# A change to a kernel

A Trainium2 kernel in raw Bass. Each change is traced through the code before it is run; then its result is given, and at the end why.

## The inputs

From the reference program:

~~~python
kernel_name = 'mk_seq_postln_d1_jaxref_r8_ed8a14'
~~~

The reference program's inputs, by name, type and shape:

~~~text
L0_attn_hidden_states: float32 [2, 1024, 512]
L0_attn_Wq: float32 [4096, 512]
L0_attn_Wk: float32 [1024, 512]
L0_attn_Wv: float32 [1024, 512]
L0_attn_Wo: float32 [512, 4096]
L0_ffn_W_base: float32 [512, 512]
L0_ffn_b_base: float32 [512]
L0_ffn_W_router: float32 [8, 512]
L0_ffn_b_router: float32 [8]
L0_ffn_lora_A: float32 [8, 512, 16]
L0_ffn_lora_B: float32 [8, 16, 512]
~~~

## The kernel

This version passes the check below. Parts that the changes do not touch are left out, as marked.

~~~python
from contextlib import ExitStack
import concourse.bass as bass
from concourse import mybir
from concourse.alu_op_type import AluOpType as ALU
ACT = mybir.ActivationFunctionType
AX = mybir.AxisListType
F32 = mybir.dt.float32
F32R = mybir.dt.float32r
BF16 = mybir.dt.bfloat16
P = 128
HEADS_PER_KV = 4
EPS = 1e-5
# ... lines 13 to 25 left out
def attention_ffn(nc, xT, x, wqT, wkvT, woT, loraB, b_base, b_router, cosT, sinT, ranks, out):
    B, S, E = x.shape
    KV = woT.shape[0]
    H = HEADS_PER_KV
    D = wkvT.shape[2] // 2
    C = E // P
    T = S // P
    TV = T - 1
    KEYS = TV * P
    R = loraB.shape[0]
    NEXP = b_router.shape[0]
    RANK = R // NEXP
    HP = H * P
# ... lines 39 to 41 left out
    with ctx:
        def sb(name, shape, dt=F32):
            return ctx.enter_context(nc.sbuf_tensor(name, shape, dt))
        def sem(name):
            return ctx.enter_context(nc.semaphore(name))
        x_hi = sb("x_hi", [P, C, S], F32R)
        x_lo = sb("x_lo", [P, C, S], F32R)
# ... lines 49 to 51 left out
        k_next = sb("k_next", [P, S])
# ... lines 53 to 57 left out
        q_lo = sb("q_lo", [P, 2, H, 2 * P], F32R)
# ... lines 59 to 61 left out
        oT_hi = sb("oT_hi", [P, HP], F32R)
        oT_lo = sb("oT_lo", [P, HP], F32R)
        wq_hi = sb("wq_hi", [P, C, HP], F32R)
        wq_lo = sb("wq_lo", [P, C, HP], F32R)
        wkv_hi = sb("wkv_hi", [P, C, 2 * D], F32R)
        wkv_lo = sb("wkv_lo", [P, C, 2 * D], F32R)
        wo_hi = sb("wo_hi", [P, H, E], F32R)
        wo_lo = sb("wo_lo", [P, H, E], F32R)
        lb_hi = sb("lb_hi", [P, E], F32R)
        lb_lo = sb("lb_lo", [P, E], F32R)
        stage = [sb(f"stage{i}", [P, 2 * HP]) for i in range(2)]
        rope_a = sb("rope_a", [P, 2 * 2 * P])
        rope_s = sb("rope_s", [P, 2 * 2 * P])
# ... lines 75 to 83 left out
        h_sb = sb("h_sb", [P, T, R + NEXP])
        bb = sb("bb", [P, E])
        small = sb("small", [P, 3 * T + 2 * NEXP + 4])
        stats = sb("stats", [P, T, 6])
        mv = sb("mv", [P, T, 2])
# ... lines 89 to 93 left out
        z = sb("z", [P, T, NEXP])
        zs = sb("zs", [P, T, NEXP])
        zc = sb("zc", [P, T, NEXP])
        zk = sb("zk", [P, T, NEXP])
        zt = sb("zt", [P, T, NEXP])
        wts = sb("wts", [P, T, NEXP])
        kz, tau, rk = (small[:, i * T:(i + 1) * T] for i in range(3))
        br = small[:, 3 * T:3 * T + NEXP]
        rank = small[:, 3 * T + NEXP:3 * T + 2 * NEXP]
        eps = small[:, 3 * T + 2 * NEXP:3 * T + 2 * NEXP + 1]
        ps_s = ctx.enter_context(nc.psum_tensor("ps_s", [P, 2, 1024], F32))
# ... lines 105 to 113 stand in the diff
        stage_in = [sem("stage_in0"), sem("stage_in1")]
        stage1_free = sem("stage1_free")
        wkv_split, wq_split, wo_split = sem("wkv_split"), sem("wq_split"), sem("wo_split")
        lb_split = sem("lb_split")
        w_hi_done = sem("w_hi_done")
        xh_done = sem("xh_done")
        xl_done = sem("xl_done")
        proj_ready = sem("proj_ready")
        half_swapped = sem("half_swapped")
        rope_cos, rope_swapped, rope_sin, rope_sum = (sem("rope_cos"), sem("rope_swapped"), sem("rope_sin"), sem("rope_sum"))
        q_hi_done, q_split = sem("q_hi_done"), sem("q_split")
        k_hi_done, k_split = sem("k_hi_done"), sem("k_split")
        v_proj, vT_copied, v_turned, v_copied = sem("v_proj"), sem("vT_copied"), sem("v_turned"), sem("v_copied")
# ... lines 127 to 135 left out
        pT_hi_done, pT_split = sem("pT_hi_done"), sem("pT_split")
        o_ready = sem("o_ready")
        oT_hi_done, oT_split = sem("oT_hi_done"), sem("oT_split")
# ... lines 139 to 144 stand in the diff
        f_biased = sem("f_biased")
        f_gated, f_gT, f_gT_hi, f_gT_lo = sem("f_gated"), sem("f_gT"), sem("f_gT_hi"), sem("f_gT_lo")
        f_out, f_sum, f_stat2, f_std2, f_rstd2, f_done = (sem("f_out"), sem("f_sum"), sem("f_stat2"), sem("f_std2"), sem("f_rstd2"), sem("f_done"))
        stored = sem("stored")
        def rope_slot(g, what, last):
            order = []
            for gg in range(T):
                if not last or gg <= 4:
                    order.append((gg, "q"))
                if not last and gg in (1, 2):
# ... lines 155 to 160 stand in the diff
        def counts(eng, b, kv):
            n = b * KV + kv
            held = {k: eng.snap(n * k) for k in (1, 2, 5, 8, 10, T * H, T * TV)}
            held["nb"] = eng.snap(n + b)
            def after(dn):
                def at(k, c):
                    return held[k] + ((dn if k == "nb" else dn * k) + c)
                return at
            return after
        def wait_apart(eng, s, count):
            eng.wait_ge(s, count)
            eng.sem_inc(waits_passed, 1)
        def tiles_of_batch(eng, b, tile):
            after = counts(eng, b, 0)
            tile(0, after(0), last=False, first=True)
            with eng.Fori(0, KV - 1) as kv:
                after = counts(eng, b, kv)
# ... lines 178 to 180 left out
            after = counts(eng, b, KV - 1)
# ... lines 182 to 186 left out
        def _(sp):
            sp.dma_start(cos_sb[:], cosT).then_inc(consts_in, 16)
            sp.dma_start(sin_sb[:], sinT).then_inc(consts_in, 16)
            sp.dma_start(rank, ranks.rearrange("(a n) -> a n", a=1).broadcast_to([P, NEXP])).then_inc(consts_in, 16)
            sp.dma_start(br, b_router.rearrange("(a n) -> a n", a=1).broadcast_to([P, NEXP])).then_inc(consts_in, 16)
            sp.dma_start(bb[:], b_base.rearrange("(a n) -> a n", a=1).broadcast_to([P, E])).then_inc(consts_in, 16)
            def load(i, src):
# ... lines 194 to 208 stand in the diff
                    sp.wait_ge(wq_split, nb + 1)
                    load(0, of_group(wkvT, kv + 1))
                    sp.wait_ge(stage1_free, n2b + 1)
                    load(1, of_group(woT, kv)[:, 0:2])
                    sp.wait_ge(wkv_split, nb + 2)
                    load(0, of_group(woT, kv)[:, 2:4])
                    sp.wait_ge(stage1_free, n2b + 2)
                    load(1, of_group(wqT, kv + 1)[:, 0:2])
                    sp.wait_ge(wo_split, b * KV + kv + 1)
# ... lines 218 to 228 stand in the diff
            nc.gpsimd.memset(mask_mid[:], 0.0).then_inc(built, 1)
            nc.gpsimd.memset(mask_end[:], 0.0).then_inc(built, 1)
            nc.gpsimd.memset(eps, EPS).then_inc(built, 1)
            pool.wait_ge(built, 4)
            nc.gpsimd.affine_select(out=ident[:], in_=ident[:], compare_op=ALU.not_equal, fill=1.0, base=0,
                                    pattern=[[-1, P]], channel_multiplier=1).then_inc(built, 1)
            for m, end in ((mask_mid, KEYS), (mask_end, KEYS + P)):
                nc.gpsimd.affine_select(out=m[:, 0:P], in_=m[:, 0:P], compare_op=ALU.is_ge, fill=MASKED, base=0,
                                        pattern=[[1, P]], channel_multiplier=-1).then_inc(built, 1)
                nc.gpsimd.affine_select(out=m[:, end - P:end], in_=m[:, end - P:end], compare_op=ALU.is_ge,
                                        fill=MASKED, base=0, pattern=[[-1, P]],
                                        channel_multiplier=1).then_inc(built, 1)
            def split(i, loaded, hi, lo, width, hi_count):
                wait_apart(pool, stage_in[i], loaded)
                src = stage[i][:, 0:width]
                nc.gpsimd.tensor_scalar(hi, src, 1.0, 1.0, ALU.mult, ALU.mult).then_inc(w_hi_done, 1)
                pool.wait_ge(w_hi_done, hi_count)
                return nc.gpsimd.tensor_tensor(lo, src, hi.bitcast(F32), ALU.subtract)
            def chunks(t, a=0, z_=C):
                return t[:, a:z_].rearrange("p c n -> p (c n)")
            def norm(at, dn, j, h):
# ... lines 250 to 260 stand in the diff
                split(0, in0 + 16, chunks(wkv_hi), chunks(wkv_lo), 2 * HP, hi0 + 1).then_inc(wkv_split, 1)
                split(1, in1 + 16, chunks(wq_hi, 0, 2), chunks(wq_lo, 0, 2), 2 * HP, hi0 + 2)\
                    .then_inc(stage1_free, 1)
                split(0, in0 + 32, chunks(wq_hi, 2, 4), chunks(wq_lo, 2, 4), 2 * HP, hi0 + 3)\
# ... lines 265 to 275 stand in the diff
                def tile(g, at, last, first=False):
                    dn, j = following(g)
                    if g == 0:
                        pool.wait_ge(v_proj, at(2, 2))
                        split(0, at(2, 0) * 16 + at(1, 0) * 16 + b2_16 + 16 * 3, chunks(wkv_hi), chunks(wkv_lo),
                              2 * HP, at(5, 4) + b4).then_inc(wkv_split, 1)
                    if not last and g in (2, 3):
                        times_sin(at, rope_slot(g - 1, "k", last), (g - 2) * 512, 512, 1)
                    if not (last and g == T - 1):
                        for h in range(H):
                            norm(at, dn, j, h)
                    if not last or g <= 4:
                        times_sin(at, rope_slot(g, "q", last), ((g + 3) // 2) % 4 * 2 * P, 2 * P, 2)
# ... lines 289 to 295 left out
                    if g == 4:
                        pool.wait_ge(proj_ready, at(10, rope_slot(4, "q", last) + 1))
                        split(1, at(2, 3) * 16 + b2_16, chunks(wq_hi, 0, 2), chunks(wq_lo, 0, 2), 2 * HP,
                              at(5, 7) + b4).then_inc(stage1_free, 1)
                        split(0, at(2, 0) * 16 + at(1, 0) * 16 + b2_16 + 16 * 5, chunks(wq_hi, 2, 4),
                              chunks(wq_lo, 2, 4), 2 * HP, at(5, 8) + b4).then_inc(wq_split, 1)
                tiles_of_batch(pool, b, tile)
                split(1, (b + 1) * (16 * (2 * KV + 2)), lb_hi[:], lb_lo[:], E, (b + 1) * (5 * KV + 4))\
                    .then_inc(lb_split, 1)
# ... lines 305 to 311 stand in the diff
                nc.tensor.matmul(out_, a_hi, b_hi, start=first, stop=False)
                nc.tensor.matmul(out_, a_hi, b_lo, start=False, stop=False)
                return nc.tensor.matmul(out_, a_lo, b_hi, start=False, stop=last)
            def project_q(bank, pair, half):
                t0 = pair * 2 * P
                for hh in range(2):
                    h = 2 * half + hh
                    for c in range(C):
                        mm = three(bank[:, hh * 2 * P:(hh + 1) * 2 * P], wq_hi[:, c, h * P:(h + 1) * P],
                                   wq_lo[:, c, h * P:(h + 1) * P], x_hi[:, c, t0:t0 + 2 * P],
                                   x_lo[:, c, t0:t0 + 2 * P], c == 0, c == C - 1)
                mm.then_inc(proj_ready, 1)
            def project_kv(bank, which, half):
                w, t0 = which * D, half * 512
                for c in range(C):
                    mm = three(bank, wkv_hi[:, c, w:w + D], wkv_lo[:, c, w:w + D], x_hi[:, c, t0:t0 + 512],
                               x_lo[:, c, t0:t0 + 512], c == 0, c == C - 1)
                mm.then_inc(v_proj if which else proj_ready, 1)
            def turn_v(bank):
                for k in range(4):
                    mm = nc.tensor.transpose(bank[:, k * P:(k + 1) * P], vT[:, k * P:(k + 1) * P], ident[:])
                mm.then_inc(v_turned, 1)
            def scores(at, dn, j, h, fresh=False):
                if j % 2 == 0 and h % 2 == 0:
                    pe.wait_ge(q_split, at(8, dn * 8 + j + h // 2 + 1))
                if not (fresh and h < 2):
                    pe.wait_ge(masked, at(T * H, dn * T * H + j * H + h - 1))
                slot, off = h % 2, (j % 2) * P
                for part, (col, kb, cnt) in enumerate(score_chunks(j, T)[1]):
                    if h == 0 and j == 0:
                        pe.wait_ge(k_split, at(2, 2 * dn + part + 1))
                    mm = three(ps_s[:, slot, col:col + cnt * P],
                               q_hi[:, (j // 2) % 2, h, off:off + P], q_lo[:, (j // 2) % 2, h, off:off + P],
                               k_hi[:, kb * P:(kb + cnt) * P], k_lo[:, kb * P:(kb + cnt) * P], True, True)
                mm.then_inc(s_ready, 1)
            def turn_p(at, g, t):
                if t == 0:
                    pe.wait_ge(normed, at(T * H, (g + 1) * H))
                k = g * TV + t
                pe.wait_ge(pT_split, at(T * TV, k - 1 + CREDIT))
                for h in range(H):
                    mm = nc.tensor.transpose(ps_t[:, k % 2, h * P:(h + 1) * P], p[:, g % 2, h, t * P:(t + 1) * P],
                                             ident[:])
                mm.then_inc(pT_ready, 1)
            def times_v(at, g, t, first=False):
# ... lines 357 to 361 left out
                pe.wait_ge(pT_split, at(T * TV, k + 1 + CREDIT))
                mm = three(ps_o[:], v_hi[:, j, :], v_lo[:, j, :], pT_hi[:, k % 2, :], pT_lo[:, k % 2, :],
                           t == 0, t == TV - 1)
                if t == TV - 1:
                    mm.then_inc(o_ready, 1)
                elif g == T - 1 and t == 3:
                    mm.then_inc(v_used, 1)
            def times_wo(at, g):
# ... lines 370 to 372 left out
                for h in range(H):
                    mm = three(ps_m[:], oT_hi[:, h * P:(h + 1) * P], oT_lo[:, h * P:(h + 1) * P],
                               wo_hi[:, h, :], wo_lo[:, h, :], h == 0, h == H - 1)
                mm.then_inc(wo_ready, 1)
            def projections_read(at, g, last):
                if g == 0:
                    pe.wait_ge(rope_swapped, at(10, 5))
                elif last and g >= 6:
                    pe.wait_ge(y_added, at(8, g - 1))
                elif not last and g in (2, 3):
                    pe.wait_ge(rope_swapped, at(10, rope_slot(g - 1, "k", last) + 1))
# ... lines 384 to 387 left out
                else:
                    pe.wait_ge(rope_swapped, at(10, rope_slot(g - 1, "q", last) + 1))
            def tile(g, at, last, first=False):
# ... lines 391 to 410 left out
                if not last or g <= 4:
                    if g == 5:
                        pe.wait_ge(wq_split, at("nb", 2))
                    if not first:
                        pe.wait_ge(y_added, at(8, g))
                    project_q(ps_m[:], ((g + 3) // 2) % 4, (g + 1) % 2)
# ... lines 417 to 421 left out
                if not last and 1 <= g <= 6:
                    pe.wait_ge(rope_swapped, at(10, rope_slot(g, "q", last) + 1))
                    if g == 1:
                        pe.wait_ge(wkv_split, at("nb", 2))
                    if g in (1, 2):
                        project_kv(ps_m[:], 0, g - 1)
                    elif g in (3, 5):
                        project_kv(ps_m[:], 1, (g - 3) // 2)
                    else:
                        pe.wait_ge(vT_copied, at(2, 3 if g == 4 else 4))
                        turn_v(ps_m[:])
                times_v(at, g, 6)
# ... lines 434 to 460 stand in the diff
                times_wo(atL, 0)
                def turn_y(i):
                    pe.wait_ge(f_norm, b * T + i + 1)
                    if i == 0:
                        pe.wait_ge(pT_split, atL(T * TV, CREDIT))
                    if i >= 2:
                        pe.wait_ge(f_lo, b * T + i - 1)
                    for c in range(C):
                        mm = nc.tensor.transpose(ps_t[:, i % 2, c * P:(c + 1) * P], y[:, i, c * P:(c + 1) * P],
                                                 ident[:])
                    mm.then_inc(f_turned, 1)
                def down(i):
                    pe.wait_ge(f_lo, b * T + i + 1)
                    if i == 0:
                        pe.wait_ge(wkv_split, (b + 1) * (KV + 1))
                        pe.wait_ge(y_added, atL(8, 0))
                    if i >= 2:
                        pe.wait_ge(f_copied, b * T + i - 1)
                    bank = (ps_m, ps_o)[i % 2]
                    for c in range(C):
                        mm = three(bank[:, 0:2 * D], x_hi[:, c, i * P:(i + 1) * P], x_lo[:, c, i * P:(i + 1) * P],
                                   wkv_hi[:, c, :], wkv_lo[:, c, :], c == 0, c == C - 1)
                    mm.then_inc(f_h, 1)
# ... lines 484 to 486 left out
                    down(i)
                    if i + 2 < T:
                        turn_y(i + 2)
# ... lines 490 to 499 stand in the diff
                    if i < 2:
                        pe.wait_ge(f_lo, b * T + T)
                    else:
                        pe.wait_ge(f_gT_lo, b * T + i - 1)
                    nc.tensor.transpose(ps_t[:, i % 2, 0:P], gated[:, i % 2, :], ident[:]).then_inc(f_gT, 1)
                def up(i):
                    pe.wait_ge(f_gT_lo, b * T + i + 1)
# ... lines 507 to 535 stand in the diff
                    nc.scalar.copy(k_hi[:, 0:K_CUT], k_next[:, 0:K_CUT]).then_inc(k_hi_done, 1)
                else:
                    nc.scalar.copy(k_hi[:, K_CUT:S], k_next[:, K_CUT:S])
                    nc.scalar.copy(k_hi[:, S:S + P], k_next[:, 0:P]).then_inc(k_hi_done, 1)
            def v_high(half):
                nc.scalar.copy(v_hi[:, 4 * half:4 * half + 4, :], v_next[:, 4 * half:4 * half + 4, :])\
                    .then_inc(v_hi_done, 1)
            def copy_vT(at, dn, half, bank):
                act.wait_ge(v_proj, at(2, 2 * dn + half + 1))
                if dn or half:
                    act.wait_ge(v_turned, at(2, 2 * dn + half))
                nc.scalar.copy(vT[:], bank).then_inc(vT_copied, 1)
            def copy_v(at, dn, half, bank):
# ... lines 549 to 551 left out
                nc.scalar.copy(v_next[:, 4 * half:4 * half + 4, :].rearrange("p k d -> p (k d)"), bank)\
                    .then_inc(v_copied, 1)
            def exp(at, dn, j, h):
                act.wait_ge(negated, at(T * H, dn * T * H + j * H + h + 1))
                nc.scalar.activation(p[:, j % 2, h, :], p[:, j % 2, h, :], ACT.Exp, bias=neg_max[:, j % 2, h:h + 1],
                                     scale=SCALE, accum_out=row_sum[:, j % 2, h:h + 1]).then_inc(exp_done, 1)
            def p_high(at, g, t):
                k = g * TV + t
                act.wait_ge(pT_ready, at(T * TV, k + 1))
                nc.scalar.copy(pT_hi[:, k % 2, :], ps_t[:, k % 2, :]).then_inc(pT_hi_done, 1)
            def tile(g, at, last, first=False):
# ... lines 563 to 589 left out
                if not last:
                    if g == 6:
                        act.wait_ge(s_ready, at(T * H, T * H))
# ... lines 593 to 599 left out
                nc.scalar.copy(oT_hi[:], ps_o[:]).then_inc(oT_hi_done, 1)
# ... lines 601 to 603 left out
            with act.Fori(0, B) as b:
                at0 = counts(act, b, 0)(0)
                for c in range(C):
                    act.wait_ge(xt_in[c], b * 16 + 16)
# ... lines 608 to 630 stand in the diff
                def h_copy(i):
                    act.wait_ge(f_h, b * T + i + 1)
                    nc.scalar.copy(h_sb[:, i, :], (ps_m, ps_o)[i % 2][:, 0:R + NEXP]).then_inc(f_copied, 1)
                for i in range(T):
                    act.wait_ge(f_turned, b * T + i + 1)
                    nc.scalar.copy(x_hi[:, :, i * P:(i + 1) * P],
                                   ps_t[:, i % 2, :].rearrange("p (c t) -> p c t", c=C)).then_inc(f_hi, 1)
                    if i >= 1:
                        h_copy(i - 1)
                h_copy(T - 1)
                def std_2(i):
# ... lines 642 to 647 stand in the diff
                        act.wait_ge(f_out, b * T + i - 1)
# ... lines 649 to 678 stand in the diff
                dve.wait_ge(k_hi_done, at(2, 2 * dn + part + 1))
                a, z_ = (0, K_CUT) if part == 0 else (K_CUT, S)
                if part:
                    nc.vector.tensor_tensor(k_lo[:, S:S + P], k_next[:, 0:P], k_hi[:, S:S + P].bitcast(F32),
                                            ALU.subtract)
                nc.vector.tensor_tensor(k_lo[:, a:z_], k_next[:, a:z_], k_hi[:, a:z_].bitcast(F32), ALU.subtract)\
                    .then_inc(k_split, 1)
            def v_low(at, dn, half):
                dve.wait_ge(v_hi_done, at(2, 2 * dn + half + 1))
                sl = (slice(None), slice(4 * half, 4 * half + 4), slice(None))
                nc.vector.tensor_tensor(v_lo[sl], v_next[sl], v_hi[sl].bitcast(F32), ALU.subtract)\
                    .then_inc(v_split, 1)
            def mask_max(at, dn, j, h):
                start = score_chunks(j, T)[0]
                mask = mask_end[:, 0:KEYS] if j == 0 else mask_end[:, P:KEYS + P] if j == T - 1 else mask_mid[:]
                u = dn * T * H + j * H + h
                wait_apart(dve, s_ready, at(T * H, u + 1))
                nc.vector.tensor_tensor_reduce(p[:, j % 2, h, :], ps_s[:, h % 2, start:start + KEYS], mask, 1.0,
                                               MASKED, ALU.add, ALU.max,
                                               row_max[:, j % 2, h:h + 1]).then_inc(masked, 1)
                dve.wait_ge(masked, at(T * H, u + 1))
                nc.vector.tensor_scalar(neg_max[:, j % 2, h:h + 1], row_max[:, j % 2, h:h + 1], -SCALE, None,
                                        ALU.mult).then_inc(negated, 1)
            def invert(at, dn, j, h):
                dve.wait_ge(exp_done, at(T * H, dn * T * H + j * H + h + 1))
                nc.vector.reciprocal(row_inv[:, j % 2, h:h + 1], row_sum[:, j % 2, h:h + 1]).then_inc(inverted, 1)
            def p_low(at, g, t):
                k = g * TV + t
                dve.wait_ge(pT_hi_done, at(T * TV, k + 1))
                nc.vector.tensor_tensor(pT_lo[:, k % 2, :], ps_t[:, k % 2, :], pT_hi[:, k % 2, :].bitcast(F32),
                                        ALU.subtract).then_inc(pT_split, 1)
            def add_y(at, g):
                i = (g - 1) % T
                dve.wait_ge(wo_ready, at(8, g))
                nc.vector.tensor_tensor(y[:, i, :], ps_m[:], y[:, i, :], ALU.add).then_inc(y_added, 1)
            def tile(g, at, last, first=False):
# ... lines 715 to 719 left out
                if keys:
                    rk_ = rope_slot(g - 1, "k", last)
                    times_cos(at, rk_, 3 + g, ps_m[:], (g - 2) * 512, 512, 1)
                if more:
                    mask_max(at, dn, j, 0)
                p_low(at, g, 2)
                if more:
                    mask_max(at, dn, j, 1)
                    invert(at, dn, j, 0)
                if keys:
# ... lines 730 to 735 stand in the diff
                    invert(at, dn, j, 1)
                p_low(at, g, 4)
                if more:
                    mask_max(at, dn, j, 3)
                    invert(at, dn, j, 2)
                q = not last or g <= 4
                pair, half = ((g + 3) // 2) % 4, (g + 1) % 2
                if q:
                    r = rope_slot(g, "q", last)
                    times_cos(at, r, 3 + g, ps_m[:], pair * 2 * P, 2 * P, 2)
                if more:
                    invert(at, dn, j, 3)
                p_low(at, g, 5)
                p_low(at, g, 6)
                if q:
                    rotated(at, r, rope_a[:])
# ... lines 752 to 757 left out
                        v_low(at, 1, 0)
                dve.wait_ge(oT_hi_done, at(8, g + 1))
                nc.vector.tensor_tensor(oT_lo[:], ps_o[:], oT_hi[:].bitcast(F32), ALU.subtract)\
# ... lines 761 to 778 stand in the diff
                    nc.vector.tensor_scalar(y[:, i, :], y[:, i, :], mv[:, i, 0:1], rstd[:, i:i + 1], ALU.subtract,
                                            ALU.mult).then_inc(f_norm, 1)
                normalise(0)
                normalise(1)
                for i in range(T):
# ... lines 784 to 787 left out
                    nc.vector.tensor_tensor(x_lo[s], ps_t[:, i % 2, :].rearrange("p (c t) -> p c t", c=C),
                                            x_hi[s].bitcast(F32), ALU.subtract).then_inc(f_lo, 1)
                def each(v):
                    return v.unsqueeze(1).broadcast_to([P, T, NEXP])
                def per_tile(v):
                    return v.unsqueeze(2).broadcast_to([P, T, NEXP])
                dve.wait_ge(f_copied, b * T + T)
                step(nc.vector.tensor_tensor(z[:], h_sb[:, :, R:R + NEXP], each(br), ALU.add))
                for i in range(T):
                    ins = nc.vector.max(zs[:, i, :], z[:, i, :])
                step(ins)
                step(nc.vector.tensor_copy(zc[:, :, 0:1], zs[:, :, 0:1]))
# ... lines 800 to 804 left out
                step(nc.vector.tensor_reduce(kz, zt[:], AX.X, ALU.add))
                step(nc.vector.tensor_tensor(zt[:], each(rank), per_tile(kz), ALU.is_equal))
                step(nc.vector.tensor_tensor(zt[:], zt[:], zc[:], ALU.mult))
                nc.vector.reciprocal(rk, kz)
                step(nc.vector.tensor_reduce(tau, zt[:], AX.X, ALU.add))
                step(nc.vector.scalar_tensor_tensor(tau, tau, -1.0, rk, ALU.add, ALU.mult))
                step(nc.vector.tensor_tensor(wts[:], z[:], per_tile(tau), ALU.subtract))
                step(nc.vector.tensor_scalar(wts[:], wts[:], 0.0, None, ALU.max))
                assert links[0] == LINKS, links
                def gate(i):
                    if i >= 2:
                        dve.wait_ge(f_gT, b * T + i - 1)
                    nc.vector.tensor_tensor(gated[:, i % 2, :].rearrange("p (e r) -> p e r", e=NEXP),
                                            h_sb[:, i, 0:R].rearrange("p (e r) -> p e r", e=NEXP),
                                            wts[:, i, :].unsqueeze(2).broadcast_to([P, NEXP, RANK]),
                                            ALU.mult).then_inc(f_gated, 1)
                def gated_low(i):
                    dve.wait_ge(f_gT_hi, b * T + i + 1)
                    s = slice((i % 2) * P, (i % 2 + 1) * P)
                    nc.vector.tensor_tensor(oT_lo[:, s], ps_t[:, i % 2, 0:P], oT_hi[:, s].bitcast(F32),
                                            ALU.subtract).then_inc(f_gT_lo, 1)
# ... lines 826 to 832 stand in the diff
                    wait_apart(dve, f_stats, b * T + i + 1)
                    nc.vector.bn_aggr(mv2[:, i, :], stats[:, i, :]).then_inc(f_stat2, 1)
                def finish(i):
# ... lines 836 to 838 left out
                    nc.vector.tensor_scalar(y[:, i, :], y[:, i, :], mv2[:, i, 0:1], rstd2[:, i:i + 1],
                                            ALU.subtract, ALU.mult).then_inc(f_done, 1)
# ... lines 841 to 843 left out
                for i in range(T):
                    if i + 1 < T:
                        gated_low(i + 1)
                    if i + 2 < T:
                        gate(i + 2)
                    add(i)
# ... lines 850 to 857 stand in the diff
                for c in range(C):
                    dve.wait_ge(xh_done, b * C + c + 1)
# ... lines 860 to 891 stand in the diff
            for k, a in ins.items()]
    out = nc.dram_tensor("out", out_shape, F32, kind="ExternalOutput").ap()
    attention_ffn(nc, *args, out)
def kernel(**inputs):
# ... lines 896 to 900 left out
    B, S, E = x.shape
    D, KV = 128, wk.shape[0] // 128
    turned = lambda w: w.reshape(KV, w.shape[0] // KV, E).transpose(0, 2, 1)
    lora_a = a["L0_ffn_lora_A"]
    NEXP, _, RANK = lora_a.shape
    down = np.zeros((1, E, 2 * D), np.float32)
    down[0, :, 0:NEXP * RANK] = lora_a.transpose(1, 0, 2).reshape(E, NEXP * RANK)
    down[0, :, NEXP * RANK:NEXP * RANK + NEXP] = a["L0_ffn_W_router"].T
    exponent = (np.arange(0, D, 2, dtype=np.float32) / np.float32(D)).astype(np.float32)
    power = np.power(10000.0, exponent.astype(np.float64)).astype(np.float32)
    inverse = (np.float32(1.0) / power).astype(np.float32)
    angle = (np.arange(S, dtype=np.float32)[None, :] * inverse[:, None]).astype(np.float64)
    cos, sin = np.cos(angle).astype(np.float32), np.sin(angle).astype(np.float32)
    ins = {
# ... lines 915 to 926 left out
    ins = {k: np.ascontiguousarray(v) for k, v in ins.items()}
# ... lines 928 to 931 left out
~~~

## The check

Each version is built for the chip and then run in the instruction-level simulator with its race detector on. The run must end, and the outputs must be finite and agree with the reference within bounds. A version can fail by a data race, a semaphore race, a deadlock, NaN or inf, wrong values, a read of memory that it has not written, or a refusal by the build. The simulator fills memory that was never written with NaN and refuses most reads of bytes that still belong to an earlier tile. The race detector takes semaphore waits and drains, with what follows from them, as order. Queue order serves between TensorE's matmuls and transposes, except in the row-tile case below; on another engine it does not order a compute instruction's write after an earlier compute instruction's read, whatever the distance. It also counts as data races, when nothing orders them, two engines on one PSUM bank and 32-partition quadrant, reads included; two matmuls from different row tiles of one tiling mode into one bank and quadrant; and two Pool instructions in which different Q7 cores both read or both write the same 16 partitions, the cores being counted from each operand's start partition. A wait on an engine's compute instruction covers its earlier compute instructions. Most reads of SBUF or PSUM bytes last written under another tensor's name are refused, padding included.

## Change 1, to the kernel above

~~~diff
--- before.py
+++ after.py
@@ -105,9 +105,15 @@
         ps_t = ctx.enter_context(nc.psum_tensor("ps_t", [P, 2, 512], F32))
         ps_o = ctx.enter_context(nc.psum_tensor("ps_o", [P, 512], F32))
         ps_m = ctx.enter_context(nc.psum_tensor("ps_m", [P, 512], F32))
-        x_raw = p[:, :, :, :].rearrange("p a h k -> p (a h k)")
+        p_flat = p[:, :, :, :].rearrange("p a h k -> p (a h k)")
+        x_raw = p_flat[:, 0:C * S]
+        first_q = [p_flat[:, C * S + i * 4 * P:C * S + (i + 1) * 4 * P] for i in range(6)]
+        assert C * S + 6 * 4 * P <= 2 * H * KEYS
+        first_rope = [(k_next[:, 0:512], rope_s[:]), (k_next[:, 512:1024], rope_a[:])] \
+            + [(first_q[2 * i], first_q[2 * i + 1]) for i in range(3)]
         consts_in = sem("consts_in")
         waits_passed = sem("waits_passed")
+        opened = sem("opened")
         built = sem("built")
         xt_in = [sem(f"xt_in{c}") for c in range(C)]
         y_in = sem("y_in")
@@ -139,6 +145,7 @@
         wo_ready = sem("wo_ready")
         y_added = sem("y_added")
         chain = sem("chain")
+        f_stat1 = sem("f_stat1")
         f_stat, f_std, f_rstd, f_norm = sem("f_stat"), sem("f_std"), sem("f_rstd"), sem("f_norm")
         f_turned, f_hi, f_lo, f_h, f_copied = (sem("f_turned"), sem("f_hi"), sem("f_lo"), sem("f_h"), sem("f_copied"))
         f_stats = sem("f_stats")
@@ -155,6 +162,8 @@
                     order.append((gg, "k"))
             return 5 + order.index((g, what))
         K_CUT = 5 * P
+        def ffn_bank(i):
+            return ps_s[:, i % 2, i // 2 % 2 * E:(i // 2 % 2 + 1) * E]
         CREDIT = 2
         gated = vT[:, 0:2 * P].rearrange("p (a n) -> p a n", a=2)
         block = ctx.enter_context(nc.Block())
@@ -194,15 +203,18 @@
                 sp.dma_start(stage[i][:].rearrange("p (c n) -> p c n", c=src.shape[1]), src).then_inc(stage_in[i], 16)
             def of_group(w, kv):
                 return w[bass.ds(kv, 1)].rearrange("a (c p) n -> p (a c) n", p=P)
+            sp.sem_inc(stored, 1)
             with sp.Fori(0, B) as b:
+                sp.wait_ge(opened, b + 1)
+                load(0, of_group(wkvT, 0))
                 for c in range(C):
                     sp.dma_start(x_raw[:, c * S:(c + 1) * S],
                                  xT[bass.ds(b, 1), c * P:(c + 1) * P, :].rearrange("a p s -> (a p) s"))\
                         .then_inc(xt_in[c], 16)
-                load(0, of_group(wkvT, 0))
                 load(1, of_group(wqT, 0)[:, 0:2])
                 sp.wait_ge(wkv_split, b * (KV + 1) + 1)
                 load(0, of_group(wqT, 0)[:, 2:4])
+                sp.wait_ge(stored, b * (16 * T) + 1)
                 sp.dma_start(y[:], x[bass.ds(b, 1)].rearrange("a (t p) e -> p (a t) e", p=P)).then_inc(y_in, 16)
                 with sp.Fori(0, KV) as kv:
                     nb, n2b = b * (KV + 1) + kv, b * (2 * KV + 1) + kv * 2
@@ -218,11 +230,7 @@
                     load(0, of_group(wqT, kv + 1)[:, 2:4])
                 sp.wait_ge(stage1_free, (b + 1) * (2 * KV + 1))
                 sp.dma_start(stage[1][:, 0:E], loraB).then_inc(stage_in[1], 16)
-                for i in range(T):
-                    sp.wait_ge(f_done, b * T + i + 1)
-                    sp.dma_start(out[bass.ds(b, 1), i * P:(i + 1) * P, :].rearrange("a s e -> (a s) e"),
-                                 y[:, i, :]).then_inc(stored, 16)
-                wait_apart(sp, stored, (b + 1) * (16 * T))
+            sp.wait_ge(stored, B * 16 * T + 1)
         @block.gpsimd
         def _(pool):
             nc.gpsimd.memset(ident[:], 0.0).then_inc(built, 1)
@@ -250,11 +258,12 @@
                 wait_apart(pool, inverted, at(T * H, dn * T * H + j * H + h + 1))
                 nc.gpsimd.tensor_scalar(p[:, j % 2, h, :], p[:, j % 2, h, :], row_inv[:, j % 2, h:h + 1], 1.0,
                                         ALU.mult, ALU.mult).then_inc(normed, 1)
-            def times_sin(at, r, t0, tokens, heads):
+            def times_sin(at, r, t0, tokens, heads, swapped=rope_s[:]):
                 pool.wait_ge(rope_swapped, at(10, r + 1))
-                s = rope_s[:].rearrange("p (h t) -> p h t", h=heads)
+                s = swapped.rearrange("p (h t) -> p h t", h=heads)
                 sn = sin_sb[:, t0:t0 + tokens].unsqueeze(1).broadcast_to([P, heads, tokens])
                 nc.gpsimd.tensor_tensor(s, s, sn, ALU.mult).then_inc(rope_sin, 1)
+            pool.sem_inc(opened, 1)
             with pool.Fori(0, B) as b:
                 hi0 = pool.snap(b * (5 * KV + 4))
                 in0, in1 = pool.snap(b * (16 * (3 * KV + 2))), pool.snap(b * (16 * (2 * KV + 2)))
@@ -265,11 +274,11 @@
                     .then_inc(wq_split, 1)
                 pool.wait_ge(consts_in, 16 * 5)
                 at0 = counts(pool, b, 0)(0)
-                times_sin(at0, 0, 0, 512, 1)
-                times_sin(at0, 1, 512, 512, 1)
-                times_sin(at0, 2, 0, 2 * P, 2)
-                times_sin(at0, 3, 0, 2 * P, 2)
-                times_sin(at0, 4, 2 * P, 2 * P, 2)
+                times_sin(at0, 0, 0, 512, 1, first_rope[0][1])
+                times_sin(at0, 1, 512, 512, 1, first_rope[1][1])
+                times_sin(at0, 2, 0, 2 * P, 2, first_rope[2][1])
+                times_sin(at0, 3, 0, 2 * P, 2, first_rope[3][1])
+                times_sin(at0, 4, 2 * P, 2 * P, 2, first_rope[4][1])
                 for h in range(H):
                     norm(at0, 0, 0, h)
                 b4, b2_16 = pool.snap(b * 4), pool.snap(b * 32)
@@ -305,7 +314,9 @@
                 for i in range(T):
                     pool.wait_ge(f_turned, b * T + i + 1)
                     nc.gpsimd.tensor_tensor(y[:, i, :], y[:, i, :], bb[:], ALU.add).then_inc(f_biased, 1)
-                pool.wait_ge(f_out, (b + 1) * T)
+                pool.wait_ge(lb_split, b + 1)
+                pool.sem_inc(opened, 1)
+                pool.wait_ge(f_out, (b + 1) * T - 3)
         @block.tensor
         def _(pe):
             def three(out_, a_hi, a_lo, b_hi, b_lo, first, last):
@@ -434,27 +445,29 @@
             pe.wait_ge(built, 9)
             with pe.Fori(0, B) as b:
                 at0 = counts(pe, b, 0)(0)
-                pe.wait_ge(xl_done, b * C + C)
                 pe.wait_ge(wkv_split, b * (KV + 1) + 1)
-                project_kv(ps_m[:], 0, 0)
-                project_kv(ps_o[:], 0, 1)
-                pe.wait_ge(rope_swapped, at0(10, 1))
-                project_kv(ps_m[:], 1, 0)
-                pe.wait_ge(rope_swapped, at0(10, 2))
-                project_kv(ps_o[:], 1, 1)
+                banks = (ps_m[:], ps_o[:], ps_t[:, 0, :], ps_t[:, 1, :])
+                for c in range(C):
+                    pe.wait_ge(xl_done, b * C + c + 1)
+                    for i, bank in enumerate(banks):
+                        w, t0 = i // 2 * D, i % 2 * 512
+                        mm = three(bank, wkv_hi[:, c, w:w + D], wkv_lo[:, c, w:w + D], x_hi[:, c, t0:t0 + 512],
+                                   x_lo[:, c, t0:t0 + 512], c == 0, c == C - 1)
+                        if c == C - 1:
+                            mm.then_inc(v_proj if i >= 2 else proj_ready, 1)
+                pe.wait_ge(wq_split, b * (KV + 1) + 1)
+                project_q(ps_s[:, 0, 0:512], 0, 0)
+                project_q(ps_s[:, 1, 0:512], 0, 1)
                 pe.wait_ge(vT_copied, at0(2, 1))
                 turn_v(ps_t[:, 0, :])
-                pe.wait_ge(wq_split, b * (KV + 1) + 1)
-                project_q(ps_m[:], 0, 0)
+                pe.wait_ge(rope_swapped, at0(10, 1))
+                project_q(ps_m[:], 1, 0)
                 pe.wait_ge(vT_copied, at0(2, 2))
                 turn_v(ps_t[:, 1, :])
-                project_q(ps_o[:], 0, 1)
-                pe.wait_ge(rope_swapped, at0(10, 3))
-                project_q(ps_m[:], 1, 0)
+                pe.wait_ge(rope_swapped, at0(10, 4))
                 for h in range(H):
                     scores(at0, 0, 0, h, fresh=True)
                 pe.wait_ge(v_copied, at0(2, 2))
-                pe.wait_ge(rope_swapped, at0(10, 4))
                 tiles_of_batch(pe, b, tile)
                 atL = counts(pe, b, KV)(0)
                 pe.wait_ge(y_added, atL(8, -1))
@@ -490,10 +503,10 @@
                 def base(i):
                     if i == 0:
                         pe.wait_ge(wq_split, (b + 1) * (KV + 1))
-                    if i >= 2:
-                        pe.wait_ge(f_sum, b * T + i - 1)
+                    if i >= 4:
+                        pe.wait_ge(f_sum, b * T + i - 3)
                     for c in range(C):
-                        three(ps_s[:, i % 2, 0:E], x_hi[:, c, i * P:(i + 1) * P], x_lo[:, c, i * P:(i + 1) * P],
+                        three(ffn_bank(i), x_hi[:, c, i * P:(i + 1) * P], x_lo[:, c, i * P:(i + 1) * P],
                               wq_hi[:, c, :], wq_lo[:, c, :], c == 0, False)
                 def turn_g(i):
                     pe.wait_ge(f_gated, b * T + i + 1)
@@ -507,29 +520,31 @@
                     if i == 0:
                         pe.wait_ge(lb_split, b + 1)
                     s = slice((i % 2) * P, (i % 2 + 1) * P)
-                    three(ps_s[:, i % 2, 0:E], oT_hi[:, s], oT_lo[:, s], lb_hi[:], lb_lo[:], False, True)\
+                    three(ffn_bank(i), oT_hi[:, s], oT_lo[:, s], lb_hi[:], lb_lo[:], False, True)\
                         .then_inc(f_out, 1)
-                base(0)
-                base(1)
+                for i in range(4):
+                    base(i)
                 turn_g(0)
                 for i in range(T):
                     if i + 1 < T:
                         turn_g(i + 1)
                     up(i)
-                    if i + 2 < T:
-                        base(i + 2)
+                    if i + 4 < T:
+                        base(i + 4)
         @block.scalar
         def _(act):
             def swap(at, r, bank):
                 act.wait_ge(rope_cos, at(10, r + 1))
-                if r > 0:
+                dst = first_rope[r][1] if r < 5 else rope_s[:]
+                if r >= 5:
                     act.wait_ge(rope_sum, at(10, r))
-                nc.scalar.copy(rope_s[0:D // 2, :], bank[D // 2:D, :]).then_inc(half_swapped, 1)
-                nc.scalar.copy(rope_s[D // 2:D, :], bank[0:D // 2, :]).then_inc(rope_swapped, 1)
+                nc.scalar.copy(dst[0:D // 2, :], bank[D // 2:D, :]).then_inc(half_swapped, 1)
+                nc.scalar.copy(dst[D // 2:D, :], bank[0:D // 2, :]).then_inc(rope_swapped, 1)
             def q_high(at, r, pair, half):
                 act.wait_ge(rope_sum, at(10, r + 1))
+                src = first_rope[r][0] if r < 5 else rope_a[:]
                 nc.scalar.copy(q_hi[:, pair % 2, 2 * half:2 * half + 2, :],
-                               rope_a[:].rearrange("p (h t) -> p h t", h=2)).then_inc(q_hi_done, 1)
+                               src.rearrange("p (h t) -> p h t", h=2)).then_inc(q_hi_done, 1)
             def k_high(at, r, part):
                 act.wait_ge(rope_sum, at(10, r + 1))
                 if part == 0:
@@ -608,23 +623,25 @@
                     nc.scalar.copy(x_hi[:, c, :], x_raw[:, c * S:(c + 1) * S]).then_inc(xh_done, 1)
                 swap(at0, 0, ps_m)
                 swap(at0, 1, ps_o)
-                copy_vT(at0, 0, 0, ps_m[:])
+                copy_vT(at0, 0, 0, ps_t[:, 0, :])
                 k_high(at0, 1, 0)
                 k_high(at0, 1, 1)
+                swap(at0, 2, ps_s[:, 0, 0:512])
                 copy_v(at0, 0, 0, ps_t[:, 0, :])
-                copy_vT(at0, 0, 1, ps_o[:])
-                swap(at0, 2, ps_m)
+                copy_vT(at0, 0, 1, ps_t[:, 1, :])
                 q_high(at0, 2, 0, 0)
+                swap(at0, 3, ps_s[:, 1, 0:512])
                 copy_v(at0, 0, 1, ps_t[:, 1, :])
-                swap(at0, 3, ps_o)
                 q_high(at0, 3, 0, 1)
                 swap(at0, 4, ps_m)
+                exp(at0, 0, 0, 0)
                 q_high(at0, 4, 1, 0)
+                exp(at0, 0, 0, 1)
                 act.wait_ge(v_copied, at0(2, 2))
                 v_high(0)
+                exp(at0, 0, 0, 2)
                 v_high(1)
-                for h in range(H):
-                    exp(at0, 0, 0, h)
+                exp(at0, 0, 0, 3)
                 tiles_of_batch(act, b, tile)
                 act.wait_ge(f_stat, b * T + T)
                 nc.scalar.activation(std[:], mv[:, :, 1], ACT.Sqrt, bias=eps, scale=1.0).then_inc(f_std, 1)
@@ -642,6 +659,10 @@
                     act.wait_ge(f_stat2, b * T + i + 1)
                     nc.scalar.activation(std2[:, i:i + 1], mv2[:, i, 1:2], ACT.Sqrt, bias=eps, scale=1.0)\
                         .then_inc(f_std2, 1)
+                def store(i):
+                    act.wait_ge(f_done, b * T + i + 1)
+                    act.dma_start(out[bass.ds(b, 1), i * P:(i + 1) * P, :].rearrange("a s e -> (a s) e"),
+                                  y[:, i, :]).then_inc(stored, 16)
                 for i in range(T):
                     act.wait_ge(f_gT, b * T + i + 1)
                     if i >= 2:
@@ -649,30 +670,36 @@
                     nc.scalar.copy(oT_hi[:, (i % 2) * P:(i % 2 + 1) * P], ps_t[:, i % 2, 0:P]).then_inc(f_gT_hi, 1)
                     if i >= 2:
                         std_2(i - 2)
+                    if i >= 3:
+                        store(i - 3)
                 std_2(T - 2)
+                store(T - 3)
                 std_2(T - 1)
-                act.wait_ge(f_out, (b + 1) * T)
+                store(T - 2)
+                store(T - 1)
         @block.vector
         def _(dve):
             def times_cos(at, r, q_before, bank, t0, tokens, heads):
-                if r > 0:
+                dst = first_rope[r][0] if r < 5 else rope_a[:]
+                if r >= 5:
                     dve.wait_ge(rope_sum, at(10, r))
-                if q_before > 0:
                     dve.wait_ge(q_split, at(8, q_before))
                 dve.wait_ge(proj_ready, at(10, r + 1))
                 cs = cos_sb[:, t0:t0 + tokens].unsqueeze(1).broadcast_to([P, heads, tokens])
-                nc.vector.tensor_tensor(rope_a[:].rearrange("p (h t) -> p h t", h=heads),
+                nc.vector.tensor_tensor(dst.rearrange("p (h t) -> p h t", h=heads),
                                         bank.rearrange("p (h t) -> p h t", h=heads), cs, ALU.mult)\
                     .then_inc(rope_cos, 1)
             def rotated(at, r, dst):
                 dve.wait_ge(rope_cos, at(10, r + 1))
                 dve.wait_ge(rope_sin, at(10, r + 1))
-                nc.vector.tensor_tensor(dst, rope_a[:], rope_s[:], ALU.add).then_inc(rope_sum, 1)
+                a, s = first_rope[r] if r < 5 else (rope_a[:], rope_s[:])
+                nc.vector.tensor_tensor(dst, a, s, ALU.add).then_inc(rope_sum, 1)
             def q_low(at, qn, r, pair, half):
                 dve.wait_ge(rope_sum, at(10, r + 1))
                 dve.wait_ge(q_hi_done, at(8, qn + 1))
                 sl = (slice(None), pair % 2, slice(2 * half, 2 * half + 2), slice(None))
-                nc.vector.tensor_tensor(q_lo[sl], rope_a[:].rearrange("p (h t) -> p h t", h=2),
+                src = first_rope[r][0] if r < 5 else rope_a[:]
+                nc.vector.tensor_tensor(q_lo[sl], src.rearrange("p (h t) -> p h t", h=2),
                                         q_hi[sl].bitcast(F32), ALU.subtract).then_inc(q_split, 1)
             def k_low(at, dn, r, part):
                 dve.wait_ge(rope_sum, at(10, r + 1))
@@ -730,6 +757,9 @@
                     rotated(at, rk_, k_next[:, (g - 2) * 512:(g - 1) * 512])
                 if not first:
                     add_y(at, g)
+                    if last and g >= 2:
+                        dve.wait_ge(y_added, at(8, g - 1))
+                        tile_stats(g - 2)
                 p_low(at, g, 3)
                 if more:
                     mask_max(at, dn, j, 2)
@@ -761,18 +791,26 @@
                     .then_inc(oT_split, 1)
                 if not last and g == 7:
                     v_low(at, 1, 1)
-            LINKS = NEXP + 14
+            def tile_stats(i):
+                nc.vector.bn_stats(stats[:, i, :], y[:, i, :]).then_inc(f_stat1, 1)
+            LINKS = NEXP + 13
             def feed_forward(b):
                 links = [0]
                 def step(ins):
                     links[0] += 1
                     ins.then_inc(chain, 1)
                     wait_apart(dve, chain, b * LINKS + links[0])
-                for i in range(T):
-                    ins = nc.vector.bn_stats(stats[:, i, :], y[:, i, :])
-                step(ins)
-                for i in range(T):
+                atL = counts(dve, b, KV)(0)
+                dve.wait_ge(y_added, atL(8, -1))
+                tile_stats(T - 2)
+                wait_apart(dve, f_stat1, b * T + T - 1)
+                for i in range(T - 1):
                     nc.vector.bn_aggr(mv[:, i, :], stats[:, i, :]).then_inc(f_stat, 1)
+                add_y(atL, 0)
+                dve.wait_ge(y_added, atL(8, 0))
+                tile_stats(T - 1)
+                wait_apart(dve, f_stat1, b * T + T)
+                nc.vector.bn_aggr(mv[:, T - 1, :], stats[:, T - 1, :]).then_inc(f_stat, 1)
                 dve.wait_ge(f_std, b + 1)
                 step(nc.vector.reciprocal(rstd[:], std[:]))
                 def normalise(i):
@@ -826,7 +864,7 @@
                 def add(i):
                     dve.wait_ge(f_out, b * T + i + 1)
                     dve.wait_ge(f_biased, b * T + i + 1)
-                    nc.vector.tensor_tensor(y[:, i, :], ps_s[:, i % 2, 0:E], y[:, i, :], ALU.add)\
+                    nc.vector.tensor_tensor(y[:, i, :], ffn_bank(i), y[:, i, :], ALU.add)\
                         .then_inc(f_sum, 1)
                     dve.wait_ge(f_sum, b * T + i + 1)
                     nc.vector.bn_stats(stats[:, i, :], y[:, i, :]).then_inc(f_stats, 1)
@@ -850,8 +888,8 @@
                     if i >= 1:
                         finish(i - 1)
                 finish(T - 1)
+            dve.sem_inc(pT_split, CREDIT)
             dve.wait_ge(built, 9)
-            dve.sem_inc(pT_split, CREDIT)
             dve.wait_ge(consts_in, 16 * 5)
             with dve.Fori(0, B) as b:
                 at0 = counts(dve, b, 0)(0)
@@ -860,32 +898,32 @@
                     nc.vector.tensor_tensor(x_lo[:, c, :], x_raw[:, c * S:(c + 1) * S], x_hi[:, c, :].bitcast(F32),
                                             ALU.subtract).then_inc(xl_done, 1)
                 times_cos(at0, 0, 0, ps_m[:], 0, 512, 1)
-                rotated(at0, 0, k_next[:, 0:512])
                 times_cos(at0, 1, 0, ps_o[:], 512, 512, 1)
-                rotated(at0, 1, k_next[:, 512:1024])
+                times_cos(at0, 2, 0, ps_s[:, 0, 0:512], 0, 2 * P, 2)
+                rotated(at0, 0, first_rope[0][0])
+                rotated(at0, 1, first_rope[1][0])
                 k_low(at0, 0, 1, 0)
+                times_cos(at0, 3, 0, ps_s[:, 1, 0:512], 0, 2 * P, 2)
+                rotated(at0, 2, first_rope[2][0])
                 k_low(at0, 0, 1, 1)
-                times_cos(at0, 2, 0, ps_m[:], 0, 2 * P, 2)
-                rotated(at0, 2, rope_a[:])
                 q_low(at0, 0, 2, 0, 0)
-                times_cos(at0, 3, 1, ps_o[:], 0, 2 * P, 2)
-                rotated(at0, 3, rope_a[:])
+                rotated(at0, 3, first_rope[3][0])
                 q_low(at0, 1, 3, 0, 1)
-                times_cos(at0, 4, 2, ps_m[:], 2 * P, 2 * P, 2)
-                rotated(at0, 4, rope_a[:])
+                times_cos(at0, 4, 0, ps_m[:], 2 * P, 2 * P, 2)
+                mask_max(at0, 0, 0, 0)
+                rotated(at0, 4, first_rope[4][0])
+                mask_max(at0, 0, 0, 1)
+                invert(at0, 0, 0, 0)
                 q_low(at0, 2, 4, 1, 0)
+                mask_max(at0, 0, 0, 2)
+                invert(at0, 0, 0, 1)
                 v_low(at0, 0, 0)
+                mask_max(at0, 0, 0, 3)
+                invert(at0, 0, 0, 2)
                 v_low(at0, 0, 1)
-                for h in range(H):
-                    mask_max(at0, 0, 0, h)
-                    if h:
-                        invert(at0, 0, 0, h - 1)
-                invert(at0, 0, 0, H - 1)
+                invert(at0, 0, 0, 3)
                 dve.wait_ge(y_in, b * 16 + 16)
                 tiles_of_batch(dve, b, tile)
-                atL = counts(dve, b, KV)(0)
-                add_y(atL, 0)
-                dve.wait_ge(y_added, atL(8, 0))
                 feed_forward(b)
 def program(nc, ins, out_shape):
     args = [nc.dram_tensor(f"in_{k}", a.shape, mybir.dt.from_np(a.dtype), kind="ExternalInput").ap()
~~~

### Trace

1. Hunks in order.
- `x_raw` shrinks to `p_flat[:, 0:C*S]`; `first_q` and `first_rope` name rope buffers in the rest of `p`, `k_next`, `rope_s`, `rope_a`. New semaphores are `opened` and `f_stat1`.
- `ffn_bank(i)` uses four 512-column pieces of `ps_s`.
- SP: `stored` gets +1, a wait on `opened` starts each batch, `load(0)` moves up, the y load waits on `stored`, and the stores leave SP.
- Pool: `times_sin` takes a buffer, `opened` is incremented, and the last wait drops to `f_out` minus 3.
- PE: the four opening projections interleave over `ps_m`, `ps_o`, `ps_t`; q goes to `ps_s`; `base` runs four ahead.
- ACT: `swap`/`q_high` buffers, a new opening order, `store`.
- DVE: `times_cos`/`rotated`/`q_low` buffers, `tile_stats`, `LINKS`, a new opening order, the CREDIT increment moved.

2. Sizes. The code's `[:, c, :]` splits and 512-wide halves give S=1024, T=8, C=4, KEYS=896. `p` holds 2*4*896 = 7168 columns. `x_raw` takes 0..4096, and six pieces of 512 end at 7168, so the assert holds with equality. Slot 2 uses 4096..5120, slot 3 5120..6144, slot 4 6144..7168.

3. Does the early `mask_max(at0,0,0,h)` hit a live rope buffer? It writes `p[:,0,h]`, 0..3584, inside `x_raw` only. The x_raw reads end in `xl_done`, which PE waits for before the scores, and DVE waits `s_ready`. That also orders DVE's own read before its write.

4. Tile 0 masks j=1: h=0 writes 3584..4480, h=1 to 5376, h=2 to 6272, h=3 to 7168. Slot 4's cos buffer, 6144..6656, is the late one. ACT reads it in `q_high(4)`, and `q_low` waits `q_hi_done` 3 for that. DVE's own `q_low` read needs more than queue order: `mask_max(0,0,0,2)` is issued after it and then waits on its own `masked`, which covers earlier DVE instructions. Pool's in-place sine is covered by `rope_sin` in `rotated`. The overlap is ordered.

5. `k_next`, `rope_s`, `rope_a` as opening buffers. Slot 1 swaps into `rope_a`. The next writer is slot 5's `times_cos`, which waits `rope_sum` 5 and `q_split` 3; ACT's slot 5 swap into `rope_s` waits `rope_sum` 5. Slots below 5 occur only through at0, since `rope_slot` starts at 5. `k_high` waits `rope_sum` 2, so both halves of `k_next` are final.

6. PE opening, banks. For c=0..3 it waits `xl_done` c+1, and each bank has its own start at c==0, so no zero region is shared. `proj_ready` reaches 2, then `v_proj` 2. `project_q(ps_m,1,0)` waits `rope_swapped` 1, after DVE and ACT have read `ps_m`. `turn_v(ps_t[:,0])` waits `vT_copied` 1, `turn_v(ps_t[:,1])` waits 2. Scores overwrite `ps_s` after `rope_swapped` 4, which covers slots 2 and 3 and also slot 1's `ps_o`. The tiles' use of `ps_t` is behind `v_copied` 2. ACT and DVE never read one bank together, because `swap` waits `rope_cos`.

7. Can the opening deadlock? DVE's cos 0,1,2 need `proj_ready` 3, which needs `wq_split` 1; Pool's first splits depend on no DVE opening work. Sum 0 and 1 need swaps 0,1. `k_low` part 0 needs `k_high`, which follows `copy_vT`, available after `v_proj` 1. Sum 2 needs swap 2, next on ACT. `q_low(2)` needs `q_high(2)`, behind `copy_v(0)` and `copy_vT(1)`; PE turns v after `vT_copied` 1. Swap 3 follows `rope_cos` 4, issued before. Cos 4 needs `proj_ready` 5. Mask 0 needs `q_split` 1 and `k_split` 2, both earlier. ACT's exp 0 precedes `q_high(4)`; DVE does mask 0, sum 4, mask 1, invert 0, `q_low(4)`. Score 2 needs `masked` 1 and `q_split` 2; mask 2 precedes invert 1; `v_high(0)` precedes exp 2, and DVE's `v_low(0)` precedes invert 2. No cycle.

8. Statistics. `add_y(at,g)` brings `y_added` to 8n+g with tile g-1. Waiting `at(8,g-1)` makes tile g-2 ready, so g=2..7 gives stats 0..5. `atL(8,-1)` readies tile 6, the seventh `f_stat1`; the wait is b*T+7. `add_y(atL,0)` does tile 7, then the wait is b*T+8. `f_stat` still counts 8. One `step` is removed, and `LINKS` goes from NEXP+14 to NEXP+13, so the assert agrees. The second `bn_stats` into `stats` follows `f_std`, which ACT gives after all `f_stat`.

9. FFN banks. base 0..3 fills four different `ps_s` banks; base(4) waits `f_sum` 1, DVE's read of bank 0; base(7) waits `f_sum` 4. Each `up(i)` uses its own bank with start False. `up(i)` precedes base(i+4), so the loop advances.

10. Stores. ACT issues 0..4 in the loop at i=3..7, then 5, 6, 7. At i, store(i-3) needs finish(i-3), done in DVE trip i-2; that trip needs `gated_low(i-1)` from ACT's trip i-1 and `std_2(i-3)`, issued in ACT's trip i-1. At the end store(5) needs only std 5; stores 6 and 7 follow std 6 and 7. No cycle.

11. `stored`. Could different increments meet a wait? At b=0 the wait is 1, SP's own increment; no ACT store can run before y_in, which follows this wait. At b=1 it is 129, the full sum of eight DMAs plus one; the final wait is also the full sum. The Trainium skill advises, in its DMA rules, that a DMA semaphore be dedicated, be 0 at first DMA use and be waited in multiples of 16; here the +1 departs from that, but every wait still asks for all increments issued so far, so no partial landing passes. This remains a residual doubt about refusal.

12. Next batch, early loads. `opened` is incremented after Pool waited all `f_turned` and `lb_split`. PE's reads of `p` precede `f_turned`; `lb_split` covers Pool's earlier reads of both stages. The `xt_in` waits of the old batch are long met. y waits for `stored`, which follows `f_done`.

13. Pool continues at `f_out` 5 of 8, so up(4) is done and base(7), issued after up(3), is earlier: `wkv` and `wq` are free. up(5..7) still read `lb_hi`, which Pool rewrites only at the next batch's end. ACT's removed `f_out` wait is replaced by `f_stat2` T and `f_done` T, both after `f_out` T, before it overwrites `x_hi`. PE's new writes to `ps_t`, `ps_m` and `ps_s` wait for `xl_done`, behind DVE's and ACT's old reads.

14. Operands: DVE and ACT take PSUM fp32 inputs with one PSUM tensor each, Pool touches SBUF only, and ACT may issue DMAs. The v-copy waits sit partly in left-out lines, and no printed line contradicts them.

15. Weighing: no unordered pair, cycle or wrong count was found. The riskiest new access is slot 4's rope buffer under tile 0's masks, closed by `dve.wait_ge(masked, ...)` after mask 2; the +1 on `stored` is second. The forecast is that the version passes.

Verdict before the run: it passes the check (chance of passing: 85 in 100).

### Result

The version passed the check.

## Why change 1 passed

A near version failed with a data race:

~~~text
RaceCondition: Single-core race (core 0)
WRITE(stage1) without proper synchronization with prior op READ(stage1) which is Pool instruction #439, but this WRITE is only synchronized with Pool instructions through #438. The current op is SDMA packets on HWDGE queue of SP (qSPDynamicHW) engines 0,1,2,3,4,5,6,7,8,9,10,11,12,13,14,15 (#59 on engine 0).
Prior Instruction I-852 :  PL TensorTensor wait:S[w_hi_done]>=R[Pool_tmp_849] out=[dt.float32r@lb_lo_set:[[512, 128], [1, 512]]] in=[dt.float32@stage1_set:[[1024, 128], [1, 512]], dt.float32@lb_hi_set:[[512, 128], [1, 512]]] op=AluOpType.subtract  update:S[lb_split]++1
[cut]
~~~

From that version to this one:

~~~diff
--- before.py
+++ after.py
@@ -315,4 +315,5 @@
                     pool.wait_ge(f_turned, b * T + i + 1)
                     nc.gpsimd.tensor_tensor(y[:, i, :], y[:, i, :], bb[:], ALU.add).then_inc(f_biased, 1)
+                pool.wait_ge(lb_split, b + 1)
                 pool.sem_inc(opened, 1)
                 pool.wait_ge(f_out, (b + 1) * T - 3)
~~~

The place most easily broken is the next batch's early reuse of `stage[1]`. Pool reads it last in each batch in the `tensor_tensor` of `split(1, ..., lb_hi[:], lb_lo[:], ...)`, which increments `lb_split`. SP's next `load(1, of_group(wqT, 0)[:, 0:2])` is gated by `sp.wait_ge(opened, b + 1)`.

A bare `pool.sem_inc(opened, 1)` does not show that subtract complete: the Trainium skill's page on PSUM says a sequencer instruction waits only for dispatch. Pool's earlier `pool.wait_ge(w_hi_done, hi_count)` covers the high copy, not the subtract. The added `pool.wait_ge(lb_split, b + 1)` waits on the subtract's own increment and, by the check's rule, covers earlier Pool work too.

The near version lacks just that line. Its message names the pair: an SP write of `stage1` against I-852, Pool #439, the subtract that updates `lb_split`, with synchronization reaching only #438 (likely the high copy).

Before change 1, SP ended each batch on `wait_apart(sp, stored, ...)`. That led through `f_done` and `f_out` to PE's `pe.wait_ge(lb_split, b + 1)`, so the read was ordered. The change moves the `stored` wait behind `load(1, ...)`, so the new line has to replace that chain. The deciding rule comes from the message and that skill page.

The trace in hindsight. Step 12 decided it: it says `lb_split` "covers Pool's earlier reads of both stages", which is what the near version lacked; step 15 ranked other accesses above it.

Step 10 is false in "needs only std 5". `finish(5)` belongs to DVE trip 6, which also runs `gated_low(7)` and `add(6)`; these need ACT's last `f_gT_hi` copy and `up(6)`. ACT issues that copy earlier, in its trip 7, so no cycle arises.

Step 4's "j=1" for tile 0 and step 14's copy waits rest on left-out lines. The pass settles, for this check, step 11's doubt about the extra 1 on `stored`; it says nothing about the chip.

To carry over. When a batch-end wait is replaced by an early "opened" signal, check that a wait or an explicit drain of the signalling engine covers its last read of every buffer the signal releases; a bare semaphore increment after that read does not show it.
